# A change to a kernel

A Trainium2 kernel in Tile. Each change is traced through the code before it is run; then its result is given, and at the end why.

## The inputs

From the reference program:

~~~python
kernel_name = 'mk_conv_seq_d4_conv_nchw512_0ebaa5'
~~~

The reference program's inputs, by name, type and shape:

~~~text
x: float32 [8, 512, 32, 32]
L0_conv_gn_scale: float32 [512]
L0_conv_gn_bias: float32 [512]
L0_conv_qkv_w: float32 [1536, 512]
L0_conv_qkv_b: float32 [1536]
L0_conv_proj_w: float32 [512, 512]
L0_conv_proj_b: float32 [512]
L0_conv_inl_w: float32 [512, 512]
L0_conv_inl_b: float32 [512]
L1_conv_Wq: float32 [64, 512]
L1_conv_bq: float32 [64]
L1_conv_Wk: float32 [64, 512]
L1_conv_bk: float32 [64]
L1_conv_Wv: float32 [512, 512]
L1_conv_bv: float32 [512]
L2_conv_bias: float32 [512]
L2_conv_up_filter: float32 [12]
L2_conv_down_filter: float32 [12]
L3_conv_router_w: float32 [8, 512]
L3_conv_router_b: float32 [8]
L3_conv_w1: float32 [8, 128, 512, 1, 1]
L3_conv_w2: float32 [8, 128, 128, 3, 3]
L3_conv_w3: float32 [8, 512, 128, 1, 1]
L3_conv_g1: float32 [128]
L3_conv_b1: float32 [128]
L3_conv_m1: float32 [128]
L3_conv_v1: float32 [128]
L3_conv_g2: float32 [128]
L3_conv_b2: float32 [128]
L3_conv_m2: float32 [128]
L3_conv_v2: float32 [128]
L3_conv_g3: float32 [512]
L3_conv_b3: float32 [512]
L3_conv_m3: float32 [512]
L3_conv_v3: float32 [512]
~~~

## The kernel

This version passes the check below. Parts that the changes do not touch are left out, as marked.

~~~python
from contextlib import ExitStack, nullcontext
import concourse.bass as bass
import concourse.tile as tile
from concourse import mybir
from concourse.bass import ts
from concourse.masks import make_identity
from concourse._compat import with_exitstack
F32 = mybir.dt.float32
BF16 = mybir.dt.bfloat16
AF = mybir.ActivationFunctionType
ALU = mybir.AluOpType
AX = mybir.AxisListType
PSUM = bass.MemoryType.PSUM
DRAM = bass.MemoryType.DRAM
P = 128
B, C, H, W = 8, 512, 32, 32
S = H * W
CC = C // P
SC = S // P
HALF = 512
NH = 8
HD = C // NH
NE = 8
NTAP = 12
SQRT2 = 2.0 ** 0.5
UP, DN = 2 * W, W
QR = C // 2
WX = 2 * C + 9 * P
WU = 2 * C + 12 * P
PARTS = ("A11", "A12", "-A22", "S1", "S2", "S3", "S4")
BOUND = 1e20
def tile_conv_sequence(tc: tile.TileContext, a: dict, out: bass.AP):
    redo = tile_sequence(tc, a, out, False)
    with tc.If(redo > 0):
        tile_sequence(tc, a, out, True)
@with_exitstack
def tile_sequence(ctx: ExitStack, tc: tile.TileContext, a: dict, out: bass.AP, shifted: bool):
    nc = tc.nc
    run = "s" if shifted else "u"
    const = ctx.enter_context(tc.tile_pool(name=f"const_{run}", bufs=1))
    big = ctx.enter_context(tc.tile_pool(name=f"big_{run}", bufs=7))
    work = ctx.enter_context(tc.tile_pool(name=f"work_{run}", bufs=2))
    small = ctx.enter_context(tc.tile_pool(name=f"small_{run}", bufs=4))
    spill = ctx.enter_context(tc.tile_pool(name=f"spill_{run}", bufs=1, space=DRAM))
    ps_sc = ctx.enter_context(tc.tile_pool(name=f"ps_sc_{run}", bufs=2, space=PSUM))
    ps_tp = ctx.enter_context(tc.tile_pool(name=f"ps_tp_{run}", bufs=2, space=PSUM))
    ps_mm = ctx.enter_context(tc.tile_pool(name=f"ps_mm_{run}", bufs=2, space=PSUM))
    def big_tile(name, shape):
        return big.tile(shape, F32, tag="big", name=name)
    def bank(pool=None, name="mm"):
        pool = pool or ps_mm
        return pool.tile([P, HALF], F32, tag="bank", name=name)
    def tmp(name, n=HALF):
        if n == HALF:
            return work.tile([P, n], F32, tag="half", name=name, bufs=2)
        return work.tile([P, n], F32, tag="tmp", name=name, bufs=6)
    def sums(name):
        return work.tile([P, S], F32, tag="sums", name=name, bufs=2)
    def load_x(b):
        t = big_tile(f"x_{b}", [P, CC, S])
        for cc in range(CC):
            nc.sync.dma_start(t[:, cc, :], a["x"][b, ts(cc, P), :])
        return t
    x_next = load_x(0)
    ident = const.tile([P, P], F32, name="ident")
    make_identity(nc, ident)
    group_mean = const.tile([P, P], F32, name="group_mean")
# ... lines 68 to 70 left out
    eps = const.tile([P, 1], F32, name="eps")
    nc.vector.memset(eps, 1e-5)
    def load_const(key, pool=const):
        t = pool.tile(list(a[key].shape), F32, name=key, bufs=1)
        nc.gpsimd.dma_start(t, a[key])
        return t
    gn_scale, gn_bias = load_const("gn_scale"), load_const("gn_bias")
    qkv_b, inl_b, proj_b = load_const("qkv_b"), load_const("inl_b"), load_const("proj_b")
    ones = const.tile([P, P], F32, name="ones")
    nc.vector.memset(ones, 1.0)
    seen = const.tile([P, HALF], F32, name="seen")
    nc.vector.memset(seen, 0.0)
    NG = 2 * CC
    seen_sums = const.tile([P, B, 2 * NG], F32, name="seen_sums")
    nc.vector.memset(seen_sums, 0.0)
    v_row = const.tile([P, C], F32, name="v_row")
    qk1_b = const.tile([P, 1], F32, name="qk1_b")
    nc.gpsimd.dma_start(qk1_b[0:HD, :], a["bq"])
    nc.gpsimd.dma_start(qk1_b[HD:P, :], a["bk"])
    row_bias = const.tile([P, C], F32, name="row_bias")
    bias2 = tmp("bias2")
    up_h = const.tile([P, UP], F32, name="up_h")
    up_v = const.tile([P, UP], F32, name="up_v")
    dn_v = const.tile([P, DN], F32, name="dn_v")
    dn_h = const.tile([P, DN], F32, name="dn_h")
    def layer2_constants():
# ... lines 97 to 99 left out
        def scratch(name, n):
            used[0] += n
            assert used[0] <= S, used
            return setup[:, used[0] - n : used[0]]
        def count(name, pattern, base, per_partition):
            n = 1
            for _, k in pattern:
                n *= k
            t = scratch(name, n)
            nc.gpsimd.iota(
                t, pattern, base=base, channel_multiplier=per_partition,
                allow_small_or_imprecise_dtypes=True,
            )
            return t
# ... lines 114 to 123 left out
        def placed(name, idx, taps):
            n = idx.shape[1]
            t = scratch(f"placed_{name}", n)
            at = apart[:, 0 : n * NTAP].rearrange("p (n k) -> p n k", k=NTAP)
            wide = [t.unsqueeze(1).to_broadcast([P, n, NTAP]) for t in (tap, taps)]
            nc.vector.tensor_tensor(
                at, idx.unsqueeze(2).to_broadcast([P, n, NTAP]), wide[0], ALU.is_equal
            )
            nc.vector.tensor_tensor(at, at, wide[1], ALU.mult)
            nc.vector.tensor_reduce(t, at, AX.X, ALU.add)
            return t
        def turned(name, op, t):
            rows, n = op.shape[1], t.shape[1]
            wide = scratch(f"wide_{name}", P)
            nc.vector.tensor_copy(
                wide.rearrange("p (r k) -> p r k", k=n),
                t.unsqueeze(1).to_broadcast([P, P // n, n]),
            )
            ps = bank(ps_tp, f"turned_{name}")
            nc.tensor.transpose(ps[:, 0:rows], wide[0:rows, :], ident[0:rows, 0:rows])
            nc.vector.tensor_copy(op, ps[:, 0:rows])
        yield
        t = placed("up_h", at_up_h, taps_up)
        yield
        turned("up_h", up_h, t)
        yield
        t = placed("up_v", at_up_v, taps_up)
        yield
        turned("up_v", up_v, t)
        yield
        t = placed("dn_h", at_dn_h, taps_dn)
        yield
        turned("dn_h", dn_h, t)
        yield
        nc.vector.tensor_scalar_mul(dn_v, placed("dn_v", at_dn_v, taps_dn), SQRT2)
        yield
    across = [
        spill.tile([UP * H, QR], F32, name=f"across_{run}_{e}", tag=f"across_{e}") for e in range(2)
    ]
    back = [
        spill.tile([UP * H, QR], F32, name=f"back_{run}_{e}", tag=f"back_{e}") for e in range(2)
    ]
    def late_loads():
        nc.sync.dma_start(v_row, a["v_b"].partition_broadcast(P))
        nc.sync.dma_start(row_bias, a["bv"].partition_broadcast(P))
        nc.sync.dma_start(bias2, a["bias"].partition_broadcast(P))
    pooled = const.tile([P, CC, B], F32, name="pooled")
    router_w = const.tile([P, CC, NE], F32, name="router_w")
    router_b = const.tile([P, NE], F32, name="router_b")
    rw = const.tile([P, B, NE], F32, name="rw")
    mixed = [spill.tile([P, WX], F32, name=f"mixed_{run}_{b}", tag=f"mixed_{b}") for b in range(B)]
    def router_sums(b):
        parts = small.tile([P, CC, NE], F32, tag="parts", bufs=1, name=f"parts_{b}")
        nc.vector.tensor_tensor(
            parts, router_w, pooled[:, :, b].unsqueeze(2).to_broadcast([P, CC, NE]), ALU.mult
        )
        nc.vector.tensor_add(parts[:, 0:2, :], parts[:, 0:2, :], parts[:, 2:4, :])
        nc.vector.tensor_add(parts[:, 0, :], parts[:, 0, :], parts[:, 1, :])
        return parts[:, 0, :]
    def route(b, parts):
        ps = bank(ps_tp, f"router_{b}")
        nc.tensor.matmul(ps[:, 0:NE], ones, parts, start=True, stop=True)
        nc.vector.scalar_tensor_tensor(
            rw[:, b, :], ps[:, 0:NE], 1.0 / S, router_b, ALU.mult, ALU.add
        )
    def routed(b):
        nc.scalar.activation(rw[:, b, :], rw[:, b, :], AF.Sigmoid)
    def premix(b, halves=False):
        half, slots = NE // 2, 2
        read = big_tile(f"experts_{b}", [P, 2, NE, QR])
        pieces = [(at, min(QR, WX - at)) for at in range(0, WX, QR)]
        views, made = {}, {}
        def load(i):
            at, n = pieces[i]
            views[i] = [read[:, i % slots, ts(h, half), 0:n] for h in range(2)]
            nc.sync.dma_start(read[:, i % slots, :, 0:n], a["experts"][:, :, at : at + n])
        for i in range(slots):
            load(i)
        yield
        for i, (at, n) in enumerate(pieces):
            lo, hi = views.pop(i)
            def scaled(e):
                for h, t in enumerate((lo, hi)):
                    which = e + half * h
                    nc.scalar.activation(
                        t[:, e, :], t[:, e, :], AF.Copy, scale=rw[:, b, which : which + 1]
                    )
            def added(dst, x, y):
                nc.gpsimd.tensor_add(dst, x, y)
            if i % 2 == 0:
                acc = tmp(f"mix_{b}_{i}", S if halves else HALF)
            dst = acc[:, (i % 2) * QR : (i % 2) * QR + n]
            scaled(0)
            scaled(1)
            if halves:
                yield
            added(lo[:, 0:2, :], lo[:, 0:2, :], hi[:, 0:2, :])
            scaled(2)
            added(lo[:, 2, :], lo[:, 2, :], hi[:, 2, :])
            added(lo[:, 0, :], lo[:, 0, :], lo[:, 2, :])
            scaled(3)
            added(lo[:, 3, :], lo[:, 3, :], hi[:, 3, :])
            added(lo[:, 1, :], lo[:, 1, :], lo[:, 3, :])
            added(dst, lo[:, 0, :], lo[:, 1, :])
            if i % 2 == 1 or i == len(pieces) - 1:
                first = at + n - (i % 2 * QR + n)
                nc.gpsimd.dma_start(mixed[b][:, first : at + n], acc[:, 0 : at + n - first])
            if i + slots < len(pieces):
                load(i + slots)
            yield
    spilled = [spill.tile([C, S], F32, name=f"spill_{run}_{b}", tag=f"spill_{b}") for b in range(B)]
    def row_shifts(name, q, k, dst):
        neg_max = small.tile([P, SC], F32, tag="neg_max", name=f"neg_max_{name}")
        for ic in range(SC):
            ps = ps_sc.tile([P, S], F32, tag="scores", name=f"rows_{name}_{ic}")
            for h in range(2):
                nc.tensor.matmul(
                    ps[:, ts(h, HALF)], q[h][:, ts(ic, P)], k[h], start=True, stop=True
                )
            nc.vector.tensor_reduce(neg_max[:, ic : ic + 1], ps, AX.X, ALU.max, negate=True)
        ps = ps_sc.tile([P, S], F32, tag="scores", name=f"shift_{name}")
        for ic in range(SC):
            nc.tensor.transpose(ps[0:1, ts(ic, P)], neg_max[:, ic : ic + 1], ident)
        for d in dst:
            nc.vector.tensor_copy(d, ps[0:1, :])
    def scores_T(ps, k, q, shift):
        for r in range(2):
            nc.tensor.matmul(ps[r], k[r], q[r], start=True, stop=(shift is None))
        if shift is not None:
            for r in range(2):
                nc.tensor.matmul(
                    ps[r], ones[HD * r : HD * r + 1, :], shift[r], start=False, stop=True
                )
    def channel_stats(b, x):
        stats = sums(f"stats_{b}")[:, 0 : CC * 2 * 6].rearrange(
            "p (c h s) -> p c h s", c=CC, h=2
        )
        mv = small.tile([P, CC, 2], F32, tag="mv", bufs=2, name=f"mv_{b}")
        for cc in range(CC):
            for h in range(2):
                nc.vector.bn_stats(stats[:, cc, h, :], x[:, cc, ts(h, HALF)])
            nc.vector.bn_aggr(mv[:, cc, :], stats[:, cc, :, :].rearrange("p h s -> p (h s)"))
        return mv
    def norm_factors(b, mv, made):
        mean_c, var_c = mv[:, :, 0], mv[:, :, 1]
        ps = bank(ps_tp, f"gn_mean_{b}")
        nc.tensor.matmul(ps[:, 0:CC], group_mean, mean_c, start=True, stop=True)
        mean = small.tile([P, CC], F32, tag="gmean", bufs=2, name=f"gmean_{b}")
        nc.vector.tensor_copy(mean, ps[:, 0:CC])
        dev = small.tile([P, CC], F32, tag="gdev", bufs=2, name=f"gdev_{b}")
        nc.vector.tensor_sub(dev, mean_c, mean)
        nc.vector.tensor_mul(dev, dev, dev)
        nc.vector.tensor_add(dev, dev, var_c)
        yield
        ps = bank(ps_tp, f"gn_var_{b}")
        nc.tensor.matmul(ps[:, 0:CC], group_mean, dev, start=True, stop=True)
        mul = small.tile([P, CC], F32, tag="gmul", bufs=2, name=f"gmul_{b}")
        nc.scalar.activation(mul, ps[:, 0:CC], AF.Sqrt, bias=eps)
        nc.vector.reciprocal(mul, mul)
        nc.vector.tensor_mul(mul, mul, gn_scale)
        add = small.tile([P, CC], F32, tag="gadd", bufs=2, name=f"gadd_{b}")
        nc.vector.tensor_mul(add, mean, mul)
        nc.vector.tensor_sub(add, gn_bias, add)
        made.extend((mul, add))
        yield
    def group_norm(x, mul, add, eng):
        for cc in range(CC):
            at, by = x[:, cc, :], (mul[:, cc : cc + 1], add[:, cc : cc + 1])
            if eng is nc.vector:
                eng.tensor_scalar(at, at, *by, ALU.mult, ALU.add)
            else:
                eng.activation(at, at, AF.Identity, scale=by[0], bias=by[1])
    def project(ps, w, col, src, sh):
        for cc in range(CC):
            nc.tensor.matmul(
                ps, w[:, cc, col : col + P], src[:, cc, ts(sh, HALF)],
                start=(cc == 0), stop=(cc == CC - 1),
            )
    stored = {
        key: spill.tile([P, len(PARTS), 2, QR], F32, name=f"stored_{run}_{key}", tag=f"w_{key}")
        for key in ("q", "k", "v", "inl", "proj", "v1")
    }
    def weight(key, b):
        if not b:
            return weight_sums(key, *weight_quarters(key, tmp(f"raw_{key}", S)))
        t = wpool.tile([P, len(PARTS), 2, QR], F32, tag="w", name=f"w_{key}_{b}", bufs=3)
        nc.sync.dma_start(t, stored[key])
        return t
    def weight_quarters(key, raw):
        t = wpool.tile([P, len(PARTS), 2, QR], F32, tag="w", name=f"w_{key}_0", bufs=3)
        src = a["qkv_wT"][:, "qkv".index(key) * C :] if key in "qkv" else a[key + "_wT"]
        raw = raw.rearrange("p (a cc o) -> p a cc o", a=2, o=QR)
        a21, a22 = raw[:, 0], raw[:, 1]
        for dst, i, j in ((t[:, 0], 0, 0), (t[:, 1], 0, 1), (a21, 1, 0), (a22, 1, 1)):
            nc.sync.dma_start(
                dst, src[j * QR : j * QR + QR, i * QR : i * QR + QR].rearrange(
                    "(cc p) o -> p cc o", p=P
                )
            )
        return t, a21, a22
    def weight_sums(key, t, a21, a22, held=None):
        if held is not None:
            for i in (3, 5, 2):
                nc.gpsimd.tensor_copy(t[:, i, 0, 0:1], held)
        nc.gpsimd.tensor_add(t[:, 3], a21, a22)
        nc.gpsimd.tensor_sub(t[:, 4], t[:, 3], t[:, 0])
        nc.gpsimd.tensor_sub(t[:, 5], t[:, 0], a21)
        nc.gpsimd.tensor_sub(t[:, 6], t[:, 1], t[:, 4])
        nc.gpsimd.tensor_scalar(t[:, 2], a22, -1.0, None, ALU.mult)
        nc.gpsimd.dma_start(stored[key], t)
        return t
    def first_sums(t, a21, a22, held):
        nc.vector.tensor_copy(t[:, 3, 0, 0:1], held)
        nc.vector.tensor_add(t[:, 3], a21, a22)
        nc.vector.tensor_sub(t[:, 4], t[:, 3], t[:, 0])
    def first_rest(t, a21, a22):
        nc.vector.tensor_copy(t[:, 5, 0, 0:1], t[:, 4, 0, 0:1])
        nc.vector.tensor_sub(t[:, 5], t[:, 0], a21)
        nc.scalar.mul(t[:, 2], a22, -1.0)
        nc.vector.tensor_sub(t[:, 6], t[:, 1], t[:, 4])
        nc.gpsimd.dma_start(stored["q"], t)
        return t
    def sum_tiles(name):
        made = big_tile(f"T_{name}", [P, 8, HALF])
        at = ((0, 1), (7, 2), (6, 3), (5, 4))
        return [[made[:, i, :] for i in pair] for pair in at]
    def quarter_sum(t, src, cc, which):
        b11, b12 = src[:, cc, 0:HALF], src[:, cc, HALF:S]
        b21, b22 = src[:, cc + 2, 0:HALF], src[:, cc + 2, HALF:S]
        operands = ((b12, b11), (b22, t[0][cc]), (b22, b12), (t[1][cc], b21))
        for i in which:
            nc.vector.tensor_sub(t[i][cc], *operands[i])
    def quarter_sums(name, src):
        t = sum_tiles(name)
        for cc in range(2):
            quarter_sum(t, src, cc, range(4))
        return t
    def product(name, wt, src, sums_of, made, rows=False, within=None):
        banks = {"A": [bank(name=f"{name}_A{u}") for u in range(2)]}
        for key in "XY":
            two = ps_sc.tile([P, S], F32, tag="scores", name=f"{name}_{key}")
            banks[key] = [two[:, ts(u, HALF)] for u in range(2)]
        b11, b21, b22 = src[:, 0:2, 0:HALF], src[:, 2:4, 0:HALF], src[:, 2:4, HALF:S]
        order = (
            ("P1", "A", "A11", b11), ("C11", "A", "A12", b21), ("U2", "X", "S2", 1),
            ("U3", "X", "S3", 2), ("C22", "Y", "S1", 0), ("C21", "X", "-A22", 3),
            ("C12", "Y", "S4", b22),
        )
        for what, key, part, data in order:
# ... lines 373 to 375 left out
            else:
                data = [data[:, cc] for cc in range(2)]
            opens = what in ("P1", "U2", "C22")
            steps = [(u, s, cc) for u in range(2) for s in range(2 if rows else 1) for cc in range(2)]
            if within is not None and what == "U2":
                steps.sort(key=lambda step: step[2])
            for u, s, cc in steps:
# ... lines 383 to 394 left out
            for u in range(2):
                made(what, u, banks[key][u])
            yield
    def all_of(gen):
        for _ in gen:
            pass
    def pair_tmp(name):
        t = tmp(name, S)
        return [t[:, ts(u, HALF)] for u in range(2)]
    def channels(name, dst, bias):
        keep = {}
        def made(what, u, ps):
            lo, hi = bias[:, u : u + 1], bias[:, u + 2 : u + 3]
            first, second = slice(0, HALF), slice(HALF, S)
            if what in ("P1", "U2", "U3") and u == 0:
                keep[what] = pair_tmp(f"{name}_{what}")
            if what == "P1":
                nc.scalar.copy(keep["P1"][u], ps)
            elif what == "C11":
                nc.scalar.activation(dst[:, u, first], ps, AF.Identity, bias=lo)
            elif what in ("U2", "U3"):
                nc.vector.tensor_add(keep[what][u], ps, keep["P1"][u])
            else:
                at, add, term = {
                    "C22": (dst[:, u + 2, second], hi, "U3"),
                    "C21": (dst[:, u + 2, first], hi, "P1"),
                    "C12": (dst[:, u, second], lo, "U2"),
                }[what]
                nc.vector.scalar_tensor_tensor(at, ps, add, keep[term][u], ALU.add, ALU.add)
        return made
    def positions(name, dst, row=None):
        keep = {}
        def made(what, u, ps):
            def at(half, cols):
                return dst[:, 4 * half + 2 * u : 4 * half + 2 * u + 2, ts(cols, QR)]
            def two(t):
                return t.rearrange("p (s o) -> p s o", o=QR)
            def wide(cols):
                return row[:, ts(cols, QR)].unsqueeze(1).to_broadcast([P, 2, QR])
            ps = two(ps)
            if what in ("P1", "U2", "U3") and u == 0:
                keep[what] = pair_tmp(f"{name}_{what}")
                if what == "P1" and row is not None:
# ... lines 438 to 440 left out
            if what == "P1":
                if row is None:
                    nc.scalar.copy(first, ps)
                else:
                    nc.vector.tensor_add(first, ps, wide(0))
                    nc.vector.tensor_add(second, ps, wide(1))
            elif what == "C11":
                if row is None:
                    nc.scalar.copy(at(0, 0), ps)
                else:
                    nc.vector.tensor_add(at(0, 0), ps, wide(0))
            elif what in ("U2", "U3"):
                nc.vector.tensor_add(two(keep[what][u]), ps, first if what == "U2" else second)
            else:
                to, term = {
                    "C22": (at(1, 1), two(keep["U3"][u])),
                    "C21": (at(0, 1), second),
                    "C12": (at(1, 0), two(keep["U2"][u])),
                }[what]
                nc.vector.tensor_add(to, ps, term)
        return made
    def inner_step(name, hf):
        keep = {}
        def step(t, c, half):
            dst = hf[:, c, ts(half, HALF)]
            nc.vector.scalar_tensor_tensor(dst, t, 0.1, dst, ALU.mult, ALU.add)
        def tanh(t, ps, c):
            nc.scalar.activation(t, ps, AF.Tanh, bias=inl_b[:, c : c + 1])
        def made(what, u, ps):
            if what in ("P1", "C11", "U2", "U3") and u == 0:
                keep[what] = pair_tmp(f"{name}_{what}")
            if what == "P1":
                nc.scalar.copy(keep["P1"][u], ps)
            elif what == "C11":
                tanh(keep["C11"][u], ps, u)
                step(keep["C11"][u], u, 0)
            elif what in ("U2", "U3"):
                nc.vector.tensor_add(keep[what][u], ps, keep["P1"][u])
            else:
                term, c = {"C22": ("U3", u + 2), "C21": ("P1", u + 2), "C12": ("U2", u)}[what]
                t = keep[term][u]
                nc.vector.tensor_add(t, ps, t)
                tanh(t, t, c)
                if what == "C21":
                    step(t, c, 0)
                elif what == "C12":
                    step(t, c, 1)
                    step(keep["U3"][u], u + 2, 1)
        return made
    def residual(name, x):
        keep = {}
        def made(what, u, ps):
            x11, x12 = x[:, u, 0:HALF], x[:, u, HALF:S]
            x21, x22 = x[:, u + 2, 0:HALF], x[:, u + 2, HALF:S]
            lo, hi = proj_b[:, u : u + 1], proj_b[:, u + 2 : u + 3]
            if what == "P1":
                if u == 0:
                    keep["P1"] = pair_tmp(f"{name}_P1")
                nc.scalar.copy(keep["P1"][u], ps)
                return
            dst, add = {
                "C11": (x11, lo), "U2": (x12, lo), "U3": (x22, hi), "C21": (x21, hi),
                "C22": (x22, None), "C12": (x12, None),
            }[what]
            if add is None:
                nc.vector.tensor_add(dst, ps, dst)
            else:
                nc.vector.scalar_tensor_tensor(dst, ps, add, dst, ALU.add, ALU.add)
            t = keep["P1"][u]
            if what == "U2":
                nc.vector.tensor_add(x12, x12, t)
            elif what == "U3":
                lower = x[:, u + 2, :].rearrange("p (h n) -> p h n", h=2)
                nc.vector.tensor_add(
                    lower, lower, t.unsqueeze(1).to_broadcast([P, 2, HALF])
                )
        return made
    def queries(b, h, t, w):
        q = big_tile(f"q_{b}", [P, CC, S])
        return q, product(f"q_{b}", w["q"], h, t, channels(f"q_{b}", q, qkv_b[:, 0:CC]))
    def keys(b, h, t, w):
        k = big_tile(f"k_{b}", [P, CC, S])
        return k, product(
            f"k_{b}", w["k"], h, t, channels(f"k_{b}", k, qkv_b[:, CC : 2 * CC])
        )
    def values(b, h, t, w):
        v = big_tile(f"v_{b}", [P, SC, C])
        return v, product(f"v_{b}", w["v"], h, t, positions(f"v_{b}", v, v_row), rows=True)
    def early_exp(b):
        early = small.tile([P, 1], F32, tag="early", bufs=1, name=f"early_{b}")
        tc.keep_in_program_order(nc.scalar.activation(early, eps, AF.Exp))
    def first_qkv(h, w):
        made = []
        all_of(norm_factors(0, channel_stats(0, h), made))
        group_norm(h, *made, nc.vector)
        first_sums(*held["q"], h[:, CC - 1, 0:1])
        t = quarter_sums("h_0", h)
        w["q"] = first_rest(*held["q"])
        for key in "kv":
            w[key] = weight_sums(key, *held[key], t[3][1][:, 0:1])
        q, parts = queries(0, h, t, w)
        all_of(parts)
        nc.vector.tensor_add(row_bias, row_bias, bias2)
        w["inl"] = weight("inl", 0)
        k, parts = keys(0, h, t, w)
        for _ in range(2):
            next(parts)
        early_exp(0)
        all_of(parts)
        w["proj"] = weight("proj", 0)
        v, parts = values(0, h, t, w)
        all_of(parts)
        w["v1"] = weight("v1", 0)
        return q, k, v
    def layer0(b, q, k, v, w):
        hf = big_tile(f"hf_{b}", [P, CC, S])
        rows = [slice(HD * r, HD * r + HD) for r in range(2)]
        shifts = None
        if shifted:
            shifts = big_tile(f"shifts_{b}", [P, CC, S])
            for oc in range(CC):
                for r in range(2):
                    row_shifts(
                        f"{b}_{oc}_{r}", [q[rows[r], oc, :]] * 2,
                        [k[rows[r], oc, ts(h, HALF)] for h in range(2)],
                        [shifts[HD * r : HD * r + 1, oc, :]],
                    )
        groups = [(oc, sh) for sh in range(2) for oc in range(CC)]
        exps, accs, avs, copies = {}, {}, {}, {}
        def scores(t):
            g, jc = divmod(t, SC)
            oc, sh = groups[g]
            apart = t == 1
            if apart:
                ps = [bank(ps_tp, f"scores_{b}_{t}_{r}") for r in range(2)]
            else:
                pair = ps_sc.tile([P, S], F32, tag="scores", name=f"scores_{b}_{t}")
                ps = [pair[:, ts(r, HALF)] for r in range(2)]
            for r in range(2):
                for c in range(2):
                    nc.tensor.matmul(
                        ps[r][rows[c]],
                        k[rows[r], oc, jc * P + c * HD : jc * P + c * HD + HD],
                        q[rows[r], oc, ts(sh, HALF)],
                        start=True, stop=(shifts is None),
                    )
            if shifts is not None:
                for r in range(2):
                    for c in range(2):
                        nc.tensor.matmul(
                            ps[r][rows[c]], ones[HD * r : HD * r + 1, 0:HD],
                            shifts[HD * r : HD * r + 1, oc, ts(sh, HALF)],
                            start=False, stop=True,
                        )
            e = tmp(f"e_{b}_{t}", S)
            if apart:
                for r in range(2):
                    nc.scalar.activation(e[:, ts(r, HALF)], ps[r], AF.Exp, scale=HD ** -0.5)
            else:
                nc.scalar.activation(e, pair, AF.Exp, scale=HD ** -0.5)
            exps[t] = e
            if jc == 1:
                accs[g] = sums(f"acc_{b}_{g}")
                nc.vector.tensor_add(accs[g], exps[t - 1], e)
            elif 1 < jc < SC - 1:
                nc.vector.tensor_add(accs[g], accs[g], e)
            elif jc == SC - 1:
                nc.vector.scalar_tensor_tensor(
                    accs[g], accs[g], 1.0, e, ALU.mult, ALU.add,
# ... lines 610 to 629 left out
        def totalled(g):
            acc, ps = accs.pop(g), avs.pop(g)[0]
            for r in range(2):
                nc.tensor.matmul(
                    ps[rows[r]], ones[:, 0:HD], acc[:, ts(r, HALF)], start=True, stop=True
                )
            totals[g] = ps
            copies[g] = tmp(f"inv_{b}_{g}", HALF)
        def inverse(g, part):
            at = ts(part, QR)
            nc.vector.reciprocal(copies[g][:, at], totals[g][:, at])
        def scaled(g):
            oc, sh = groups[g]
            dst = hf[:, oc, ts(sh, HALF)]
            nc.vector.tensor_mul(dst, dst, copies[g])
        def copied(g):
            inv = copies.pop(g)
            nc.scalar.activation(
                inv, inv, AF.Copy, accum_out=seen_sums[:, b, NG + g : NG + g + 1]
            )
        def closing(g, at):
            if at == 0:
                totalled(g)
                inverse(g, 0)
            elif at == 1:
                inverse(g, 1)
            elif at == 2:
                scaled(g)
            elif at == 5:
                copied(g)
# ... lines 660 to 662 left out
        with tc.manual_schedule(engines={engines.PE, engines.DVE, engines.Activation}):
            for i in range(steps + lag):
# ... lines 665 to 669 left out
                if 0 <= g < last_g:
                    closing(g, at)
            t_hf = sum_tiles(f"hf_{b}_0")
            name = f"inl_{b}_0"
            def last_total():
                quarter_sum(t_hf, hf, 0, (0, 1))
                for at in range(3):
                    closing(last_g, at)
                quarter_sum(t_hf, hf, 1, (0, 1))
                quarter_sum(t_hf, hf, 0, (2, 3))
                quarter_sum(t_hf, hf, 1, (2, 3))
            inner = product(
                name, w["inl"], hf, t_hf, inner_step(name, hf), within=last_total
            )
            for _ in range(2):
                next(inner)
            copied(last_g)
        x = load_x(b)
        operators = layer2_constants() if b == 0 else iter(())
        next(operators, None)
        fixed = (mybir.EngineType.Activation, mybir.EngineType.SP)
        with tc.manual_schedule(engines=set(fixed)) if b else nullcontext():
            mixing = iter(())
            if b:
                routed(b - 1)
                mixing = premix(b - 1)
                next(mixing)
            slot = 0
            def mix():
                nonlocal slot
                slot += 1
                if slot % 3 == 2:
                    next(mixing, None)
            for _ in inner:
                mix()
            for it in (1, 2):
                t = quarter_sums(f"hf_{b}_{it}", hf)
                name = f"inl_{b}_{it}"
                parts = product(name, w["inl"], hf, t, inner_step(name, hf))
                for i, _ in enumerate(parts):
                    mix()
                    for _ in range(2 if i < 4 else 0):
                        next(operators, None)
            all_of(operators)
            if b + 1 < B:
                w["q"] = weight("q", b + 1)
            t = quarter_sums(f"hf_{b}_3", hf)
            for _ in product(f"proj_{b}", w["proj"], hf, t, residual(f"proj_{b}", x)):
                mix()
            all_of(mixing)
            if b + 1 < B:
                w["k"] = weight("k", b + 1)
        return x
    def layer1(b, x, w):
        qk = big_tile(f"qk1_{b}", [P, S + HALF])
        q, k = qk[:, 0:S], qk[:, S : S + HALF].rearrange("d (p j) -> d p j", j=P)
        rows = [slice(HD * r, HD * r + HD) for r in range(2)]
        t_x = quarter_sums(f"x_{b}", x)
        v = big_tile(f"v1_{b}", [P, SC, C])
        values = product(f"v1_{b}", w["v1"], x, t_x, positions(f"v1_{b}", v), rows=True)
        next(values)
        for sh in range(2):
            ps = bank(ps_tp, name=f"qk1_{b}_{sh}")
# ... lines 733 to 755 left out
        inv = small.tile([P, SC], F32, tag="inv1", bufs=2, name=f"inv1_{b}")
        accs = {}
        def scores(t):
# ... lines 759 to 769 left out
            if p == 1:
                accs[sh] = sums(f"acc1_{b}_{sh}")
                first = eT[sh][:, 0:2, :].rearrange("j r i -> j (r i)")
                nc.vector.tensor_add(accs[sh], first, e)
# ... lines 774 to 788 left out
        for _ in range(2):
            next(values)
        for first in range(0, SC, 2):
            for t in (first, first + 1):
                scores(t)
            next(values)
        all_of(values)
        if b + 1 < B:
            w["v"] = weight("v", b + 1)
# ... lines 798 to 806 left out
    def weighted_rows(b, eT, v, inv, y):
# ... lines 808 to 812 left out
        s1, s2, s3, s4 = extra[:, 0:4, :], extra[:, 4:8, :], a21, a12
        t1, t2 = (sums(f"T{i}_{b}").rearrange("p (j n) -> p j n", j=4) for i in (1, 2))
        t3, t4 = b12, b21
        def by_two(op, dst, one, two):
            for h in range(2):
                j = slice(2 * h, 2 * h + 2)
                op(dst[:, j], one[:, j], two[:, j])
        add, sub = nc.vector.tensor_add, nc.vector.tensor_sub
        banks = {"A": [bank(name=f"av1_{b}_A{u}") for u in range(2)]}
        for key in "XY":
            two = ps_sc.tile([P, S], F32, tag="scores", name=f"av1_{b}_{key}")
            banks[key] = [two[:, ts(u, HALF)] for u in range(2)]
        keep = {what: pair_tmp(f"av1_{b}_{what}") for what in ("P1", "U2", "U3")}
        def scaled(src, ic, col):
            for i in range(2):
                dst = y[:, ic + i, ts(col, QR)]
                nc.vector.scalar_tensor_tensor(
                    dst, src[:, ts(i, QR)], inv[:, ic + i : ic + i + 1], dst, ALU.mult, ALU.add
                )
        def made(what, u, ps):
            p1, u2, u3 = (keep[key][u] for key in ("P1", "U2", "U3"))
            if what == "P1":
                nc.scalar.copy(p1, ps)
            elif what == "C11":
                scaled(ps, 2 * u, 0)
            elif what == "U2":
                add(u2, ps, p1)
            elif what == "U3":
                add(u3, ps, p1)
            else:
# ... lines 843 to 851 left out
        for what, key, left, right in (
            ("P1", "A", a11, b11), ("C11", "A", a12, b21), ("U2", "X", s2, t2),
            ("U3", "X", s3, t3), ("C21", "X", a22, t4), ("C22", "Y", s1, t1),
            ("C12", "Y", s4, b22),
        ):
            for u in range(2):
                ps = banks[key][u]
                for s in range(2):
                    for j in range(4):
                        at = (2 * u + s) * P
                        nc.tensor.matmul(
                            ps[:, ts(s, QR)], left[:, j, at : at + P], right[:, j, :],
                            start=(what in ("P1", "U2", "C22") and s == 0 and j == 0),
                            stop=(s == 1 and j == 3), skip_group_check=True,
                        )
                made(what, u, ps)
                yield what, u
            if what == "C11":
                by_two(sub, s4, a12, s2)
                by_two(sub, t4, b21, t2)
    class Layer2:
        def __init__(self, b):
            self.b = b
            self.turned, self.back, self.fine = [None] * 2, [None] * 2, {}
            self.sent, self.coarse = [None] * 2, [None] * 2
        def wide(self, e, m, y, pools, copy):
            b, at = self.b, ts(e, QR)
            banks = []
            for i, pool in enumerate(pools):
                if pool is ps_sc:
                    pair = ps_sc.tile([P, S], F32, tag="scores", name=f"wide_{b}_{e}_{m}_{i}")
                    banks += [pair[:, ts(r, HALF)] for r in range(2)]
                else:
                    banks += [bank(pool, f"wide_{b}_{e}_{m}_{i}_{r}") for r in range(2)]
            for h in range(2):
                ic = 4 * m + 2 * h
                for r in range(4):
                    part = slice(W * r, W * r + W)
                    nc.tensor.matmul(
                        banks[r][HD * h : HD * h + HD, :], up_h[part, :], y[part, ic : ic + 2, at],
                        start=True, stop=True,
                    )
            dst = across[e].rearrange("(c h k) n -> h c (k n)", h=2, k=16)
            for r in range(0, 4, 2):
                t = tmp(f"wide_{b}_{e}_{m}_{r}", S)
                for i in range(2):
                    copy[r // 2](t[:, ts(i, HALF)], banks[r + i])
                first = (8 * m + 2 * r) * QR
                nc.sync.dma_start(dst[:, :, first : first + S], t)
        def turn(self, e):
            t = self.turned[e] = big_tile(f"turned_{self.b}_{e}", [P, 16, QR])
            src = across[e].rearrange("(j p) n -> p j n", p=P)
            for i in range(4):
                nc.sync.dma_start(t[:, ts(i, 4), :], src[:, ts(i, 4), :])
        def up(self, e, i):
            n = 4 * e + i
            pairs = []
            for p in range(2):
                if (2 * n + p) % 3 < 2:
                    pair = ps_sc.tile([P, S], F32, tag="scores", name=f"up_{self.b}_{n}_{p}")
# ... lines 912 to 939 left out
                    nc.tensor.matmul(
                        banks[s][W * g : W * g + W, :], dn_v[part, :],
                        fine[g // 2][part, ts(g % 2, HALF)], start=True, stop=True,
                    )
            for s in range(2):
                first = 4 * i + 2 * s
                copy = (nc.scalar.copy, nc.vector.tensor_copy)[s]
                copy(
                    self.sent[e][:, first : first + 2, :],
                    banks[s].rearrange("p (j n) -> p j n", n=QR),
                )
            dst = back[e].rearrange("(r g j) n -> g r (j n)", g=4, j=16)
            nc.sync.dma_start(dst[:, :, ts(i, S)], self.sent[e][:, ts(i, 4), :])
        def turn_back(self, e):
            t = self.back[e] = big_tile(f"back_{self.b}_{e}", [P, 16, QR])
            src = back[e].rearrange("(r p) n -> p r n", p=P)
            for i in range(2):
                nc.sync.dma_start(t[:, ts(i, 8), :], src[:, ts(i, 8), :])
        def narrow(self, e, i):
            pool = (ps_tp, ps_mm)[i]
            banks = [bank(pool, f"narrow_{self.b}_{e}_{i}_{r}") for r in range(2)]
            if i == 0:
                self.coarse[e] = []
            t = tmp(f"narrow_{self.b}_{e}_{i}", S)
            self.coarse[e].append(t.rearrange("p (r i n) -> p r i n", r=2, i=2))
            for q in range(4):
                for r in range(2):
                    part = slice(HD * r, HD * r + HD)
                    first = 8 * i + q
                    nc.tensor.matmul(
                        banks[r][W * q : W * q + W, :], dn_h[part, :],
                        self.back[e][part, first : first + 5 : 4, :], start=True, stop=True,
                    )
            for r in range(2):
                nc.vector.tensor_copy(t[:, ts(r, HALF)], banks[r])
        def channels(self, e, c, z=None):
            b, cc = self.b, 2 * e + c
            ps = ps_sc.tile([P, S], F32, tag="scores", name=f"zT_{b}_{cc}")
            for r in range(2):
                for i in range(2):
                    for k in range(2):
                        ic = 4 * r + 2 * i + k
                        nc.tensor.transpose(
                            ps[:, ts(ic, P)], self.coarse[e][i][:, r, k, ts(c, P)], ident
                        )
            t = tmp(f"z_{b}_{cc}", S) if z is None else z[:, cc, :]
            nc.scalar.activation(t, ps, AF.Copy, accum_out=pooled[:, cc, b : b + 1])
            if z is None:
                nc.sync.dma_start(spilled[b][ts(cc, P), :], t)
        def fine_passes(self):
            order = [(e, i) for e in range(2) for i in range(4)]
            lag = 2
            for n in range(len(order) + lag):
                if n < len(order):
                    self.up(*order[n])
                if n >= lag:
                    e, i = order[n - lag]
                    self.down(e, i)
                    if i == 3:
                        self.turn_back(e)
        def finish(self, z=None):
            self.narrow(0, 0)
            self.narrow(0, 1)
            self.narrow(1, 0)
            self.channels(0, 0, z)
            self.narrow(1, 1)
            self.channels(0, 1, z)
            self.channels(1, 0, z)
            self.channels(1, 1, z)
    engines = mybir.EngineType
    hand = {engines.PE, engines.DVE, engines.Activation, engines.SP}
    def between(b, eT, v, inv, y, x, w):
        two = Layer2(b)
        act, dve = nc.scalar.copy, nc.vector.tensor_copy
        with tc.manual_schedule(engines=hand):
            made, factors, stats = [], None, None
            for what, u in weighted_rows(b, eT, v, inv, y):
                if (what, u) == ("U2", 1):
                    stats = channel_stats(b + 1, x)
                elif (what, u) == ("U3", 1):
                    two.wide(0, 0, y, (ps_mm, ps_tp), (act, act))
                    factors = norm_factors(b + 1, stats, made)
                elif (what, u) == ("C21", 0):
                    next(factors)
                elif (what, u) == ("C22", 0):
                    next(factors)
                    two.wide(0, 1, y, (ps_mm, ps_tp), (act, act))
                    two.turn(0)
                elif (what, u) == ("C22", 1):
                    group_norm(x, *made, nc.scalar)
                    early_exp(b + 1)
            two.wide(1, 1, y, (ps_mm, ps_tp), (act, dve))
            t = quarter_sums(f"h_{b + 1}", x)
            q, parts = queries(b + 1, x, t, w)
            next(parts)
            two.wide(1, 0, y, (ps_sc, ps_tp), (act, act))
            two.turn(1)
            all_of(parts)
            w["inl"] = weight("inl", b + 1)
            two.fine_passes()
            k, parts = keys(b + 1, x, t, w)
            all_of(parts)
            w["proj"] = weight("proj", b + 1)
            two.finish()
            v, parts = values(b + 1, x, t, w)
            next(parts)
            sums_of = router_sums(b)
            next(parts)
            route(b, sums_of)
            all_of(parts)
            w["v1"] = weight("v1", b + 1)
        return q, k, v
    def last_across(b, eT, v, inv, y):
        two = Layer2(b)
        act, dve = nc.scalar.copy, nc.vector.tensor_copy
        with tc.manual_schedule(engines=hand):
            for what, u in weighted_rows(b, eT, v, inv, y):
                if (what, u) == ("U3", 1):
                    two.wide(0, 0, y, (ps_mm, ps_tp), (act, act))
                elif (what, u) == ("C22", 0):
                    two.wide(0, 1, y, (ps_mm, ps_tp), (act, act))
                    two.turn(0)
            two.wide(1, 1, y, (ps_mm, ps_tp), (act, dve))
            two.wide(1, 0, y, (ps_sc, ps_tp), (act, dve))
            two.turn(1)
        return two
    def last_layer2(b, two, freed):
        with tc.manual_schedule(engines=hand):
            two.fine_passes()
            freed(4)
            z = big_tile(f"z_{b}", [P, CC, S])
            two.finish(z)
            freed(6)
        return z
    with tc.tile_pool(name=f"weights_{run}", bufs=1) as wpool:
        w = {}
        held = {"q": weight_quarters("q", tmp("raw_q", S))}
        raw = big_tile("raw_kv", [P, 2, S])
        for i, key in enumerate("kv"):
            held[key] = weight_quarters(key, raw[:, i, :])
        w["qk1"] = wpool.tile([P, CC, P], F32, name="w_qk1")
        for i, key in enumerate(("q1_wT", "k1_wT")):
            nc.sync.dma_start(
                w["qk1"][:, :, ts(i, HD)], a[key].rearrange("(cc p) o -> p cc o", p=P)
            )
        late_loads()
        nc.gpsimd.dma_start(router_w, a["router_wT"].rearrange("(cc p) e -> p cc e", p=P))
        nc.gpsimd.dma_start(router_b, a["router_b"].partition_broadcast(P))
        q, k, v = first_qkv(x_next, w)
        for b in range(B):
            x = layer0(b, q, k, v, w)
            if b + 1 < B:
                x_next = load_x(b + 1)
            state = layer1(b, x, w)
            if b + 1 < B:
                q, k, v = between(b, *state, x_next, w)
            else:
                turned = last_across(b, *state)
    pool3 = ctx.enter_context(tc.tile_pool(name=f"layer3_{run}", bufs=2))
    def load_z(b):
        t = big_tile(f"z3_{b}", [P, CC, S])
        for cc in range(CC):
            nc.sync.dma_start(t[:, cc, :], spilled[b][ts(cc, P), :])
        return t
    bn = []
    for i in (1, 2, 3):
        g, be, m, v = (load_const(f"{c}{i}", pool3) for c in "gbmv")
        nc.scalar.activation(v, v, AF.Sqrt, bias=eps)
# ... lines 1108 to 1112 left out
    rim = pool3.tile([P, H + 2, W + 2], F32, bufs=1, name="rim")
    nc.gpsimd.memset(rim, 0.0)
    def load_weights(b):
        wt = pool3.tile([P, WU], F32, tag="weights", bufs=3, name=f"weights_{b}")
# ... lines 1117 to 1127 left out
    def transform_weights(b):
        u = wts[b][:, C : C + 12 * P].rearrange("p (y s o) -> p y s o", y=3, s=4)
        g0, g1, g2, even = (u[:, :, i, :] for i in range(4))
        nc.scalar.mul(g1, g1, 0.5)
        nc.vector.tensor_add(even, g0, g2)
        nc.vector.scalar_tensor_tensor(even, even, 0.5, g1, ALU.mult, ALU.subtract)
        nc.vector.scalar_tensor_tensor(g1, g1, 2.0, even, ALU.mult, ALU.add)
    def out_of_bounds():
        within = tmp("within")
        nc.vector.tensor_scalar(within, seen, BOUND, None, ALU.is_le)
        count = small.tile([P, 1], F32, tag="count", name="count")
        nc.vector.tensor_reduce(count, within, AX.X, ALU.add)
        columns = seen_sums.rearrange("p b g -> p (b g)")
        nc.vector.tensor_scalar(columns, columns, BOUND, None, ALU.is_le)
        count0 = small.tile([P, 1], F32, tag="count0", name="count0")
        nc.vector.tensor_reduce(count0, columns, AX.X, ALU.add)
        nc.vector.tensor_add(count, count, count0)
        return count
    def within_bound(count):
        ps = bank(ps_tp, "within")
        nc.tensor.matmul(ps[0:1, 0:1], count, ones[:, 0:1], start=True, stop=True)
        redo = small.tile([P, 1], mybir.dt.int32, tag="redo", name="redo")
        nc.vector.tensor_scalar(redo[0:1, :], ps[0:1, 0:1], P * (HALF + B * 2 * NG) - 0.5, None, ALU.is_lt)
        return redo
    def c1(b, g):
        ps = bank(ps_tp, name=f"c1_{b}_{g}")
        project(ps, wts[b][:, 0:C].rearrange("p (cc o) -> p cc o", o=P), 0, zs[b], g)
        nc.scalar.activation(
            rim[:, 1 + 16 * g : 17 + 16 * g, 1 : W + 1],
            ps.rearrange("p (h w) -> p h w", w=W),
            AF.Relu, bias=bn[0][1], scale=bn[0][0],
        )
    def spread(b):
        d = [rim[:, :, k : k + W - 1 : 2] for k in range(4)]
        t = pool3.tile([P, 4, (H + 2) * W // 2], F32, tag="spread", bufs=1, name=f"spread_{b}")
        to = [t[:, i, :].rearrange("p (h w) -> p h w", w=W // 2) for i in range(4)]
        nc.vector.tensor_add(to[1], d[1], d[2])
        nc.vector.tensor_sub(to[3], d[3], d[1])
        nc.vector.tensor_sub(to[2], d[2], d[1])
        nc.vector.tensor_sub(to[0], d[0], d[2])
        return t
    def c2(b, ps, i, start, stop):
        slot = (0, 1, 3, 2)[i]
        for ky in range(3):
            at = C + (4 * ky + slot) * P
            nc.tensor.matmul(
                ps, wts[b][:, at : at + P], spreads[b][:, i, 16 * ky : 16 * ky + HALF],
                start=(start and ky == 0), stop=(stop and ky == 2), skip_group_check=True,
            )
    def c3(b, h2):
        z = zs[b]
        banks = []
        for oc in range(CC):
            if oc == 2:
                banks.append([bank(ps_tp, f"c3_{b}_{oc}_{i}") for i in range(2)])
            else:
                pair = ps_sc.tile([P, S], F32, tag="scores", name=f"c3_{b}_{oc}")
                banks.append([pair[:, ts(i, HALF)] for i in range(2)])
                banks[oc].append(pair)
        def multiply(oc, i, part=0, parts=1):
            at, n = C + 12 * P + oc * P, HALF // parts
            nc.tensor.matmul(
                banks[oc][i][:, ts(part, n)], wts[b][:, at : at + P],
                h2[:, ts(i, HALF)][:, ts(part, n)], start=True, stop=True,
            )
# ... lines 1193 to 1222 left out
    def freed(t):
        if t == 4:
            zs[0] = load_z(0)
            wts[0] = load_weights(0)
            wts[1] = load_weights(1)
        elif t == 6:
            zs[1] = load_z(1)
# ... lines 1230 to 1232 left out
    with tc.manual_schedule(engines={engines.PE, engines.DVE, engines.Activation}):
# ... lines 1234 to 1239 left out
        mixing = premix(B - 1, halves=True)
        next(mixing)
        route(B - 1, sums_last)
        routed(B - 1)
        for b in range(B):
# ... lines 1245 to 1254 left out
            for _ in range(2):
                next(mixing, None)
            c2(b, odd, 3, True, True)
            c2(b, main, 2, False, False)
# ... lines 1259 to 1272 left out
            if more:
                spreads[b + 1] = spread(b + 1)
            next(mixing, None)
            if b + 3 == B:
                wts[b + 2] = load_weights(b + 2)
# ... lines 1278 to 1287 left out
    def chunks(v):
        return v.reshape(-1, P).T
    def row(v):
        return v.reshape(-1)
# ... lines 1292 to 1322 left out
def kernel(**inputs):
# ... lines 1324 to 1330 left out
    for name, v in _layout({k: _np.asarray(v) for k, v in inputs.items()}).items():
        arrays[f"in_{name}_dram"] = v
        args[name] = nc.dram_tensor(
            f"in_{name}_dram", v.shape, _mybir.dt.from_np(v.dtype), kind="ExternalInput"
        ).ap()
    out = nc.dram_tensor("out_0_dram", (B, C, S), F32, kind="ExternalOutput").ap()
# ... lines 1337 to 1341 left out
~~~

## The check

Each version is built for the chip and then run in the instruction-level simulator with its race detector on. The run must end, and the outputs must be finite and agree with the reference within bounds. A version can fail by a data race, a semaphore race, a deadlock, NaN or inf, wrong values, a read of memory that it has not written, or a refusal by the build. The simulator fills memory that was never written with NaN and refuses most reads of bytes that still belong to an earlier tile. Tile gives a tile its slot at its first write; tiles of one tag take their slots in the order in which the code first writes them, while other ready work may be reordered; a deadlock over slots is found when the kernel is built.

## Change 1, to the kernel above

~~~diff
--- before.py
+++ after.py
@@ -263,7 +263,7 @@
             for h in range(2):
                 nc.vector.bn_stats(stats[:, cc, h, :], x[:, cc, ts(h, HALF)])
             nc.vector.bn_aggr(mv[:, cc, :], stats[:, cc, :, :].rearrange("p h s -> p (h s)"))
-        return mv
+            yield mv
     def norm_factors(b, mv, made):
         mean_c, var_c = mv[:, :, 0], mv[:, :, 1]
         ps = bank(ps_tp, f"gn_mean_{b}")
@@ -531,7 +531,9 @@
         tc.keep_in_program_order(nc.scalar.activation(early, eps, AF.Exp))
     def first_qkv(h, w):
         made = []
-        all_of(norm_factors(0, channel_stats(0, h), made))
+        for mv in channel_stats(0, h):
+            pass
+        all_of(norm_factors(0, mv, made))
         group_norm(h, *made, nc.vector)
         first_sums(*held["q"], h[:, CC - 1, 0:1])
         t = quarter_sums("h_0", h)
@@ -1012,13 +1014,13 @@
         two = Layer2(b)
         act, dve = nc.scalar.copy, nc.vector.tensor_copy
         with tc.manual_schedule(engines=hand):
-            made, factors, stats = [], None, None
+            made, factors, stats = [], None, channel_stats(b + 1, x)
             for what, u in weighted_rows(b, eT, v, inv, y):
-                if (what, u) == ("U2", 1):
-                    stats = channel_stats(b + 1, x)
+                if (what, u) in (("C11", 1), ("U2", 0), ("U2", 1), ("U3", 0)):
+                    mv = next(stats)
                 elif (what, u) == ("U3", 1):
                     two.wide(0, 0, y, (ps_mm, ps_tp), (act, act))
-                    factors = norm_factors(b + 1, stats, made)
+                    factors = norm_factors(b + 1, mv, made)
                 elif (what, u) == ("C21", 0):
                     next(factors)
                 elif (what, u) == ("C22", 0):
@@ -1029,7 +1031,10 @@
                     group_norm(x, *made, nc.scalar)
                     early_exp(b + 1)
             two.wide(1, 1, y, (ps_mm, ps_tp), (act, dve))
-            t = quarter_sums(f"h_{b + 1}", x)
+            t = sum_tiles(f"h_{b + 1}")
+            for which in ((0, 1), (2, 3)):
+                for cc in range(2):
+                    quarter_sum(t, x, cc, which)
             q, parts = queries(b + 1, x, t, w)
             next(parts)
             two.wide(1, 0, y, (ps_sc, ps_tp), (act, act))
~~~

### Trace

1. The diff, hunk by hunk.
   - `channel_stats`: `return mv` becomes `yield mv` inside the `cc` loop, so it is a generator with four stops. It touches the `stats` tile (pool `work`, tag `sums`, `bufs=2`), the `mv` tile (pool `small`, tag `mv`, `bufs=2`) and `x`.
   - `first_qkv`: the generator is exhausted by a `for mv` loop, and then `norm_factors(0, mv, made)` is called.
   - `between`, initialisation: `stats` is now the generator object, created before the loop over `weighted_rows`.
   - `between`, loop: `next(stats)` is called at (C11,1), (U2,0), (U2,1) and (U3,0). `norm_factors` at (U3,1) takes `mv`.
   - `between`, after `two.wide(1, 1, ...)`: `quarter_sums` is expanded into `sum_tiles` plus `quarter_sum` calls with `which` (0,1) and then (2,3). It writes one tile of tag `big`.

2. Generator counts. The body yields after `bn_aggr` for cc = 0, 1, 2, 3, so there are four yields. The four `next` calls in `between` reach all of them: (C11,1) does cc 0, (U2,0) cc 1, (U2,1) cc 2, (U3,0) cc 3. No `StopIteration` arises. `weighted_rows` goes P1, C11, U2, U3, C21, C22, C12 with u = 0, 1 in each, so (U3,1) comes after the fourth call. `mv` is bound and all 4 columns pairs `[P, CC, 2]` are written before `norm_factors` reads them. In `first_qkv` the `for` loop runs all four trips and leaves `mv` bound to the same tile. Every statistic is complete where it is read.

3. Branch conditions. `("U3", 0)` is in the new tuple and `("U3", 1)` stays in its own `elif`, so neither shadows the other. `("C21",0)`, `("C22",0)` and `("C22",1)` are unchanged.

4. Expanded quarter sums. `quarter_sum` operands: i = 0 is b12 − b11; i = 1 is b22 − `t[0][cc]`; i = 2 is b22 − b12; i = 3 is `t[1][cc]` − b21. With order (0,1) for cc 0, (0,1) for cc 1, (2,3) for cc 0, (2,3) for cc 1, each `t[0]` and `t[1]` is written before it is read. `sum_tiles` maps the pairs (0,1), (7,2), (6,3), (5,4) to disjoint eighths. All subtractions are on VectorE between SBUF operands at partition 0. The tile is still one of tag `big`, first written at the same place, so the values are the same as before.

5. First write of the `stats` tile. The call `sums(f"stats_{b}")` sits in the generator's body, so it runs at the first `next`, now at (C11,1). The first `bn_stats` is its first write and needs a slot of tag `sums`, which has two. Who holds them at that moment?
   - `weighted_rows` makes `t1, t2 = (sums(f"T{i}_{b}")...)`, two tiles of the same tag and pool, before its loop.
   - T2 must already be written at (C11,1). The printed statements between that yield and the next read of `t2` are only `by_two(sub, s4, a12, s2)` and then `by_two(sub, t4, b21, t2)`, which reads it.
   - T1 is the right operand of C22. The lines that fill it are left out. `t3` aliases `b12` and is read by the U3 product. The printed loop has no write of `t3`, and neither do the printed P1, C11, U2 and U3 branches of `made`, so `t3` is filled ahead of the loop. By the same scheme as `quarter_sum`, T1 takes b12 − b11 and has to be formed before b12 is overwritten; T2 is b22 − T1, so T1 also precedes T2.
   Both slots are therefore held when the first `bn_stats` is reached.

6. Could either slot come free in time? T1 is held until the C22 matmuls, far later. T2's remaining readers after (C11,1), in code order:
   - the two VectorE instructions of `by_two(sub, t4, b21, t2)`, emitted when the generator resumes after the (C11,1) yield;
   - the U2 matmuls with `right = t2`, for u = 0 and u = 1, s = 0, 1, j = 0..3, which is 16 matmuls.
   All of these are traced after `next(stats)` returns. The `stats` tile can take T2's slot only after all of them are done.

7. Can the scheduler let those readers go first? The block is `with tc.manual_schedule(engines=hand)`, and `hand` is {PE, DVE, Activation, SP}. VectorE keeps the written order there. Its stream is now: C11's `scaled` for u = 1, then `bn_stats` for cc = 0 half 0, then the remaining statistics, then `by_two(sub, s4, ...)`, then `by_two(sub, t4, b21, t2)`. The `bn_stats` waits for the release of T2. That release waits for the `t4` subtraction, which stands behind the `bn_stats` on the same engine. This is a cycle: `bn_stats` → slot of T2 → `sub t4` → `bn_stats`. PE does not break it either: U2 needs the matmuls that read T2, and the slot waits for these as well as for the VectorE reader.

8. Compare the code before the change. There the first `bn_stats` came at (U2,1). By then the `t4` subtraction and all 16 U2 matmuls, including those of u = 1, were already traced, so T2's last reader preceded the new tile and its slot was obtainable. The moved first write crosses exactly the readers that formerly came before it.

9. Could a third slot exist or an earlier tile be the one freed? `sums` always passes `bufs=2` on tag `sums`. The `acc1_{b}_{sh}` tiles of `layer1` precede T1 and T2, which have taken over those slots. With T1 live to C22 and T2 live to U2, no slot remains. The question of a spare slot closes on `bufs=2`.

10. Remaining places. `mv` in tag `mv` with two slots is one tile per sample, as before. In `first_qkv` the `stats_0` tile is the first of tag `sums` and finds both slots free. The first failing sample is b = 0, inside `between`, which is traced whenever `b + 1 < B`.

11. Weighing. Steps 2 to 4 find the values and operands sound. Steps 5 to 7 give a circular wait over a `sums` slot that holds on every schedule, because VectorE order is fixed by hand. A slot cycle is found when the kernel is built, before any race or value could be seen. The one inferred piece is T1's fill ahead of the loop, which the overwrite of b12 supports. The forecast is a deadlock.

Verdict before the run: it deadlocks (chance of passing: 4 in 100).

### Result

The version deadlocked.

~~~text
DeadlockException: Deadlock detected!
Tile stats_1_1962 (needed by I-1964, InstBNStats from kernel.py::264) is waiting for a slot of tag 'sums' of pool 'work_u' (bufs=2); all of that tag's slots are held by T1_0_1903, T2_0_1904.
If the tiles on a line above must be live at the same time, raise bufs= for their tag or give some of them another tag.
  line 1342, in kernel: with _tile.TileContext(nc) as tc:
~~~

## Trying a fix

Steps 5 to 7 found it: `stats_1_1962`, written by `I-1964`, lacks a `sums` slot because `T1_0_1903` and `T2_0_1904` hold both (`bufs=2`). The statistics need only 48 columns, so their own small tile removes the dependence and keeps all four stops.

~~~diff
--- before.py
+++ after.py
@@ -256,7 +256,5 @@
                 )
     def channel_stats(b, x):
-        stats = sums(f"stats_{b}")[:, 0 : CC * 2 * 6].rearrange(
-            "p (c h s) -> p c h s", c=CC, h=2
-        )
+        stats = small.tile([P, CC, 2, 6], F32, tag="stats", bufs=1, name=f"stats_{b}")
         mv = small.tile([P, CC, 2], F32, tag="mv", bufs=2, name=f"mv_{b}")
         for cc in range(CC):
~~~

The first `bn_stats` no longer waits for T1 or T2, and VectorE can go on to the `t4` subtraction. One `stats` slot suffices, since the previous sample's `bn_aggr` readers come much earlier. The tile adds 192 bytes per partition; the printed pools leave a few KiB, though omitted allocations could use that. The `mv` tile has two slots, and `x` is loaded before `layer1`. Space is the main remaining risk, and it looks small. Chance of passing: 91 in 100.

The patched version passed the check.

The run confirms that the statistics, in a tile of their own, build and pass at all four stops, and that the space sufficed; the patched version was not run on a chip. The patch cures the fault and gives up no part of the change, only 192 bytes per partition. The "few KiB" left by the printed pools is an estimate, since some allocations are left out. The split quarter sums passed along with it and were not tested alone.

## Why change 1 failed

The rule that decides is stated with the check: a tile gets its slot at its first write, and a deadlock over slots is found at build. Before the change the first `bn_stats` stood at `("U2", 1)`, behind the `t4` subtractions on VectorE and with all the U2 matmuls already in PE's order, so T2's slot came free without waiting for anything behind the statistics.

On a chip. The build stops while the instructions are being ordered, so no program exists and nothing reaches a chip.

The trace in hindsight. The forecast was right, and steps 5 to 7 decided it. The counts hold on recounting: four yields against four `next` calls, two VectorE instructions for the `t4` subtraction, and 2 × 2 × 4 = 16 U2 matmuls. Step 7 is wrong in one detail: of the remaining statistics, only the second `bn_stats` and the `bn_aggr` of cc 0 stand before the two `by_two` calls, since the generator yields after each cc. The cycle needs only the first `bn_stats`, so the forecast is not affected. Step 5 inferred from left-out lines that T1 and T2 are filled ahead of the loop; the message settles that both hold slots at that point, not where each was filled. It also bears out step 9 on there being no spare slot, though not its remark on which `acc1` tiles held the slots before. The patched version passed with all four stops kept, so the shared tag was the only fault that the check found in the change.

To carry over. When a tile's first write moves earlier in a hand-ordered stream, list the live tiles of its tag at the new point and check that no use of the one it must replace comes later on the same engine, or waits on another engine for work that does.
